# A change to a kernel

A Trainium2 kernel in raw Bass. Each change is traced through the code before it is run; then its result is given, and at the end why.

## The inputs

From the reference program:

~~~python
kernel_name = 'mk_flamingo_gated_d1_seqx_r4_0db451'
~~~

The reference program's inputs, by name, type and shape:

~~~text
x: float32 [4, 1024, 256]
ctx_1024: float32 [4, 77, 256]
itok_BxS_0_511: int32 [4, 1024]
g_xattn: float32 [1]
g_ffn: float32 [1]
L0_xattn_Wq: float32 [256, 256]
L0_xattn_Wkv: float32 [512, 256]
L0_xattn_Wo: float32 [256, 256]
L0_ffn_W_in: float32 [256, 1024]
L0_ffn_b_in: float32 [1024]
L0_ffn_W_out: float32 [1024, 256]
L0_ffn_b_out: float32 [256]
~~~

## The kernel

This version passes the check below. Parts that the changes do not touch are left out, as marked.

~~~python
from contextlib import ExitStack
import concourse.bass as bass
from concourse import mybir
P = 128
ALU = mybir.AluOpType
ACT = mybir.ActivationFunctionType
AX = mybir.AxisListType
F32 = mybir.dt.float32
F16 = mybir.dt.float16
# ... lines 10 to 16 stand in the diff
A_LEVELS = 32767.0
NEG = -3.4028234663852886e38
POW2_BITS = 0x7F800000
HALF_TOP = 16384.0
def flamingo_kernel(nc, x, ctx_kv, seg, g_xattn, g_ffn, w_q, w_kv, w_o, w_in, b_in, w_out, b_out, out):
    NB, LQ, D = x.shape
# ... lines 23 to 27 left out
    C = D // P
    FC = F // P
    TB = LQ // P
    NT = NB * TB
    NP = NT // 2
    NG = NT // 4
    GT = 4 * P
    SCALE = float(HD) ** -0.5
    with ExitStack() as ctx:
        def sem(name):
            return ctx.enter_context(nc.semaphore(name))
        base = (nc.sbuf_base + 63) // 64 * 64
        size = {F32: 4, I32: 4, F16: 2, BF16: 2, I16: 2}
        class Region:
            def __init__(self, start, length):
                self.at, self.end = start, start + length
            def put(self, name, shape, dt):
                n = size[dt]
                for d in shape[1:]:
                    n *= d
                off = (self.at + 31) // 32 * 32
                self.at = off + n
                assert self.at <= self.end, (name, self.at - self.end)
                return nc.alloc_sbuf_tensor_at(name, shape, dt, offset=off)
        HID = FC * GT * 4 * NG
# ... lines 53 to 65 stand in the diff
        win8 = keep_r.put("win8", [P, C, F], F16)
        wout8 = keep_r.put("wout8", [P, FC, D], F16)
        ident = keep_r.put("ident", [P, P], F32)
        ident16 = keep_r.put("ident16", [P, P], F16)
        neg = keep_r.put("neg", [P, NT, KW], F32)
# ... lines 71 to 76 left out
        amax_wout = keep_r.put("amax_wout", [P, FC], F32)
        sc_win = keep_r.put("sc_win", [P, FC], F32)
        sc_wout = keep_r.put("sc_wout", [P, FC], F32)
        rel_wout = keep_r.put("rel_wout", [P, FC], F32)
        top_wout = keep_r.put("top_wout", [P, 3], F32)
# ... lines 82 to 90 stand in the diff
        woT = a_r.put("woT", [P, C, D], F32)
        def pair(name, shape, dt=F32):
            return [a_r.put(f"{name}{i}", shape, dt) for i in range(2)]
        xT, q = pair("xT", [P, C, 2 * P]), pair("q", [P, 2, D])
        prod, vsel = pair("prod", [P, KW, D]), pair("vsel", [P, KW, D])
        o, oT, xn2 = pair("o", [P, 2, D]), pair("oT", [P, C, 2 * P]), pair("xn2", [P, 2, D])
# ... lines 97 to 101 left out
        mv, ve, rstd, nbias = pair("mv", [P, 2, 2]), pair("ve", [P, 2]), pair("rstd", [P, 2]), pair("nbias", [P, 2])
# ... lines 103 to 112 left out
        wout_ld = pre2_r.put("wout_ld", [P, FC, D], F32)
        w_i16 = pre2_r.put("w_i16", [P, FC, D], I16)
        win_f16 = pre2_r.put("win_f16", [P, FC, D], F16)
        seg_t = keep_r.put("seg_t", [P, NT], I32)
        seg_f = keep_r.put("seg_f", [P, NT], F32)
        jo = keep_r.put("jo", [U, KW], F32)
        kvp = keep_r.put("kvp", [U, 4, NB], F32)
# ... lines 120 to 126 stand in the diff
        y = [c_r.put(f"y{i}", [P, 4, D], F32) for i in range(2)]
        bank01 = ctx.enter_context(nc.psum_tensor("bank01", [P, 1024], F32))
        bank23 = ctx.enter_context(nc.psum_tensor("bank23", [P, 1024], F32))
        bank45 = ctx.enter_context(nc.psum_tensor("bank45", [P, 1024], F32))
        bank67 = ctx.enter_context(nc.psum_tensor("bank67", [P, 1024], F32))
        wide = [bank01, bank23, bank45, bank67]
        ps_k, ps_v = bank01, bank23
        ps_t, ps_q = bank45[:, 0:512], bank45[:, 512:1024]
        ps_o, ps_y = bank67[:, 0:512], bank67[:, 512:1024]
        s_x = [sem(f"x_loaded{b}") for b in range(NB)]
        s_ctx, s_wkv, s_segb, s_segt = sem("ctx_loaded"), sem("wkv_loaded"), [sem(f"segb_loaded{b}") for b in range(NB)], sem("segt_loaded")
        s_wq, s_wo, s_win, s_wout = sem("wq_loaded"), sem("wo_loaded"), sem("win_loaded"), sem("wout_loaded")
        s_small, s_gate = sem("bin_loaded"), sem("gates_bout_loaded")
        s_ident0, s_ident, s_jo = sem("ident_zeroed"), sem("ident_ready"), sem("jo_ready")
        s_const = sem("consts_ready")
# ... lines 142 to 144 left out
        s_wqTp, s_wqT, s_woTp, s_woT = sem("wqT_in_psum"), sem("wqT_ready"), sem("woT_in_psum"), sem("woT_ready")
# ... lines 146 to 148 left out
        s_wout8, s_rel = sem("wout8_ready"), sem("wout_row_ratio")
# ... lines 150 to 153 left out
        s_mv, s_ve, s_rstd, s_nb = sem("mean_var_ready"), sem("var_eps_ready"), sem("rstd_ready"), sem("norm_bias_ready")
        s_wqc = sem("wq_centred")
        s_xTp, s_xT = sem("xT_in_psum"), sem("xT_ready")
        s_qp, s_q = sem("q_in_psum"), sem("q_ready")
        s_kp, s_prod, s_red = sem("k_in_psum"), sem("qk_products"), sem("scores_summed")
        s_masked, s_smax, s_shift = sem("scores_masked"), sem("score_max"), sem("scores_shifted")
        s_exp, s_ssum, s_srec, s_p = sem("exp_ready"), sem("exp_sum"), sem("exp_sum_inv"), sem("probs_ready")
        s_vp, s_vc2 = sem("v_in_psum"), sem("v_copied")
        s_pv, s_pv2, s_o = sem("pv_products"), sem("pv_halves"), sem("o_tile_ready")
        s_oTp, s_oT, s_yp, s_x1 = sem("oT_in_psum"), sem("oT_ready"), sem("attn_out_in_psum"), sem("x1_ready")
# ... lines 164 to 180 stand in the diff
        out_d = out.rearrange("b (p t) d -> b p t d", p=P)
        kv_ap = [((bank23, bank67)[b // 2], b % 2 * 512) for b in range(NB)]
        ON_ACT = (3, FC - 1)
        BIN_AT = NB * U
        def by_dve(f):
            return f - sum(a < f for a in ON_ACT)
        def first(u, n):
            return not isinstance(u, int) or u >= n
        block = ctx.enter_context(nc.Block())
        @block.sync
        def _(sp):
            sp.dma_start(ctx_ld[0:LKV, :, :], ctx_kv.rearrange("b j d -> j b d")).then_inc(s_ctx, 16)
            sp.dma_start(wkv_ld[:], w_kv.rearrange("(c p) d -> p c d", p=P)).then_inc(s_wkv, 16)
            sp.dma_start(xres[:, 0:TB, :], x_d[0]).then_inc(s_x[0], 16)
            sp.dma_start(wo_ld[:], w_o.rearrange("(c p) d -> p c d", p=P)).then_inc(s_wo, 16)
            sp.dma_start(win_ld[:], w_in.rearrange("(c p) f -> p c f", p=P)).then_inc(s_win, 16)
            for b in range(1, NB):
                sp.dma_start(seg_i[:, b * LQ:(b + 1) * LQ], seg[b].partition_broadcast(U)).then_inc(s_segb[b], 16)
# ... lines 199 to 209 stand in the diff
        @block.gpsimd
# ... lines 211 to 216 stand in the diff
            for m in (ident, ident16):
                pool.affine_select(out=m[:], in_=m[:], compare_op=ALU.not_equal, fill=1.0, base=0,
                                   pattern=[[-1, P]], channel_multiplier=1).then_inc(s_ident, 1)
            pool.iota(jo[:], pattern=[[1, KW]], base=0, channel_multiplier=1,
                      allow_small_or_imprecise_dtypes=True).then_inc(s_jo, 1)
            def inv_std1(b):
                at = slice(b * TB, (b + 1) * TB)
                pool.wait_ge(s_mv1, b + 1)
                pool.tensor_tensor(ve1[:, at], mv1[:, at, 1], consts[:, 0:TB], ALU.add).then_inc(s_ve1, 1)
                pool.wait_ge(s_ve1, b + 1)
                pool.tensor_tensor(rstd1[:, at], ve1[:, at], consts[:, TB:2 * TB], ALU.pow).then_inc(s_rstd1, 1)
            def inv_std2(u, k):
                pool.wait_ge(s_mv, u + 1)
                if u >= 2:
                    pool.wait_ge(s_nb, u - 1)
                    pool.wait_ge(s_xn2, u - 1)
                pool.tensor_tensor(ve[k][:], mv[k][:, :, 1], consts[:, 0:2], ALU.add).then_inc(s_ve, 1)
                pool.wait_ge(s_ve, u + 1)
                pool.tensor_tensor(rstd[k][:], ve[k][:], consts[:, TB:TB + 2], ALU.pow).then_inc(s_rstd, 1)
            def weigh_v(u, k, t):
# ... lines 237 to 240 left out
                pool.tensor_tensor(v3, v3, pr[k][:, t].rearrange("p o h -> p (o h)").unsqueeze(2).broadcast_to([P, KW * H, HD]),
                                   ALU.mult).then_inc(s_pv, 1)
                pool.wait_ge(s_pv, n + 1)
                pool.tensor_tensor(vsel[t][:, 0:2, :], vsel[t][:, 0:2, :], vsel[t][:, 2:4, :], ALU.add).then_inc(s_pv2, 1)
# ... lines 245 to 247 left out
                pool.tensor_tensor(o[k][:, t, :], vsel[t][:, 0, :], vsel[t][:, 1, :], ALU.add).then_inc(s_o, 1)
            def step(i, k):
                if 4 <= i < NP + 4:
                    inv_std2(i - 4, k)
                if 2 <= i < NP + 2:
# ... lines 253 to 285 stand in the diff
            act.dma_start(bin_ld[:], b_in.rearrange("(c p) -> c p", p=P)).then_inc(s_small, 16)
            act.dma_start(wq_ld[:], w_q.rearrange("(c p) d -> p c d", p=P)).then_inc(s_wq, 16)
            act.dma_start(seg_i[:, 0:LQ], seg[0].partition_broadcast(U)).then_inc(s_segb[0], 16)
            act.dma_start(seg_t[:].rearrange("p (b t) -> p b t", b=NB), seg.rearrange("b (p t) -> p b t", p=P)).then_inc(s_segt, 16)
# ... lines 290 to 298 left out
            copy(ctxT[:], bank67[:].rearrange("p (c n) -> p c n", c=C)[:, :, 0:NB * U]).then_inc(s_ctxT, 1)
# ... lines 300 to 302 left out
            def kv_high(b):
                act.wait_ge(s_kvscale, b // 2 + 1)
                t, c0 = kv_ap[b]
                act.activation(kvtab[:, b, 0, :], t[0:U, c0:c0 + 2 * D], ACT.Copy, scale=kvp[:, 2, b:b + 1]).then_inc(s_kvhi, 1)
            def round_win(hf):
                act.wait_ge(s_winsc, hf + 1)
# ... lines 309 to 312 left out
                act.wait_ge(s_winq, 2 * hf + 1)
                fs = slice(hf * FC // 2, (hf + 1) * FC // 2)
                copy(win_f16[:, fs, :], w_i16[:, fs, :]).then_inc(s_winq, 1)
            def norm2(u, k):
                if first(u, 2):
# ... lines 318 to 324 stand in the diff
            def evac_oT(u, k):
                act.wait_ge(s_oTp, u + 1)
                if first(u, 2):
                    act.wait_ge(s_yp, u - 1)
                copy(oT[k][:].rearrange("p c n -> p (c n)"), ps_o).then_inc(s_oT, 1)
            def copy_v(u, t):
                n = 2 * u + t
                act.wait_ge(s_vp, n + 1)
                if first(n, 2):
                    act.wait_ge(s_o, n - 1)
                copy(vsel[t][:].rearrange("p o d -> p (o d)"), ps_v[:]).then_inc(s_vc2, 1)
            def exp(u, k):
                act.wait_ge(s_shift, u + 1)
                act.activation(e[k][:].rearrange("p t o h -> p (t o h)"), s[k][:].rearrange("p t o h -> p (t o h)"),
                               ACT.Exp, scale=SCALE).then_inc(s_exp, 1)
            def evac_xn2T(u, k):
                act.wait_ge(s_xn2Tp, u + 1)
                hold(u)
                copy(xn2T[:, u // 2, :, k * 2 * P:(k + 1) * 2 * P], ps_t.rearrange("p (c n) -> p c n", c=C)).then_inc(s_xn2T, 1)
# ... lines 344 to 348 left out
            def evac_q(u, k):
# ... lines 350 to 352 left out
                act.wait_ge(s_rstd1, u // (TB // 2) + 1)
                for t in range(2):
                    ins = act.activation(q[k][:, t, :], ps_q[:, t * D:(t + 1) * D], ACT.Copy,
                                         scale=rstd1[:, 2 * u + t:2 * u + t + 1])
                ins.then_inc(s_q, 1)
            def keep_win8(hf):
                act.wait_ge(s_w8p, hf + 1)
                copy(win8[:, :, hf * F // 2:(hf + 1) * F // 2],
# ... lines 361 to 368 stand in the diff
                if on(3):
                    evac_oT(i - 3, 1 - k)
                if on(2) and i < NP + 1:
                    copy_v(i - 2, 1)
                if on(0):
                    evac_xT(i, k)
                if on(4):
                    norm2(i - 4, k)
                if on(0):
                    evac_q(i, k)
            evac_xT(0, 0)
            act.wait_ge(s_woTp, 1)
            copy(woT[:].rearrange("p c d -> p (c d)"), ps_y).then_inc(s_woT, 1)
# ... lines 382 to 384 left out
            act.wait_ge(s_gate, 48)
            act.activation(tanhs[:], gates[:], ACT.Tanh).then_inc(s_tanh, 1)
# ... lines 387 to 398 stand in the diff
            act.activation(qx[:, 6:7], consts[:, 0:1], ACT.Gelu)
            def gelu(g, k):
                for f in range(FC):
# ... lines 402 to 404 left out
                    act.activation(hidden[:, g, f, :], bank, ACT.Gelu, bias=bin_[:, f:f + 1],
                                   scale=zscale[:, f:f + 1]).then_inc(s_h, 1)
            with act.Fori(0, NG) as g:
                gelu(g, 0)
            act.wait_ge(s_qhs, 2)
            act.wait_ge(s_rel, 1)
            def round_h(g, k):
                for m in range(FC // 2):
                    n = g * (FC // 2) + m
# ... lines 414 to 420 stand in the diff
                        act.wait_ge(s_hq, n + 1)
                        if first(g, 1):
                            if f == FC - 1:
                                act.wait_ge(s_acc, g * 4)
                            else:
                                act.wait_ge(s_hused, (g - 1) * (FC - 1) + f + 1)
                        act.activation(hhi[f][:], hq[m][:, 1, :], ACT.Copy,
                                       scale=rel_wout[:, f:f + 1]).then_inc(s_hhia, 1)
            def scale_out(g, k):
                if first(g, 2):
                    act.wait_ge(s_stored[k], 8 * g - 8 * k)
                for t in range(4):
# ... lines 433 to 438 stand in the diff
                scale_out(g - 1, 1 - g % 2)
            with act.Fori(2, NG // 2) as j:
# ... lines 441 to 447 stand in the diff
            pe.wait_ge(s_ctx, 32)
            for b in range(NB):
                for c in range(C):
                    mm = pe.transpose(bank67[:, c * 512 + b * U:c * 512 + (b + 1) * U], ctx_ld[:, b, c * P:(c + 1) * P],
                                      ident[0:U, 0:U])
# ... lines 453 to 460 left out
            def weight_T(dst, ld, landed, n, done):
# ... lines 462 to 465 left out
                mm.then_inc(done, 1)
            pe.wait_ge(s_ctxT, 2)
            pe.wait_ge(s_wkvT, 1)
            def project_kv(b):
                t, c0 = kv_ap[b]
                for c in range(C):
                    mm = pe.matmul(t[0:U, c0:c0 + 2 * D], ctxT[:, c, b * U:(b + 1) * U], wkvT[:, c, :],
                                   start=(c == 0), stop=(c == C - 1))
                mm.then_inc(s_kv, 1)
# ... lines 475 to 477 left out
            def transpose_o(u, k):
                if u < NP - 1:
                    pe.wait_ge(s_o, 2 * u + 2)
                else:
                    pe.wait_ge(s_o, 2 * u + 1)
                    pe.wait_ge(s_olast, 1)
                if first(u, 1):
                    pe.wait_ge(s_oT, u)
                for t in range(2):
                    for c in range(C):
                        mm = pe.transpose(ps_o[:, c * 2 * P + t * P:c * 2 * P + (t + 1) * P], o[k][:, t, c * P:(c + 1) * P], ident[:])
                mm.then_inc(s_oTp, 1)
            def gather(dst, col, u, t, done):
# ... lines 491 to 497 left out
                mm.then_inc(done, 1)
# ... lines 499 to 503 left out
            def gather_v(u, t):
                n = 2 * u + t
                if first(n, 1):
                    pe.wait_ge(s_vc2, n)
                gather(ps_v, D, u, t, s_vp)
            def project(dst, src, w, done):
# ... lines 510 to 513 left out
                mm.then_inc(done, 1)
            def attn_out(u, k):
                pe.wait_ge(s_oT, u + 1)
                if first(u, 1):
                    pe.wait_ge(s_x1, u)
# ... lines 519 to 524 stand in the diff
                    pe.wait_ge(s_xT, u + 5)
                for t in range(2):
                    for c in range(C):
                        mm = pe.transpose(ps_t[:, c * 2 * P + t * P:c * 2 * P + (t + 1) * P], xn2[k][:, t, c * P:(c + 1) * P], ident[:])
                mm.then_inc(s_xn2Tp, 1)
            def transpose_x(u, k):
                pe.wait_ge(s_x[u // (TB // 2)], 16)
# ... lines 532 to 540 left out
            def queries(u, k):
                pe.wait_ge(s_xT, u + 1)
                if first(u, 1):
                    pe.wait_ge(s_q, u)
                project(ps_q, xT[k], wqT, s_qp)
            def step(i, k):
                on = lambda lag: lag <= i < NP + lag
                if on(2):
                    gather_v(i - 2, 0)
                if on(5):
                    transpose_xn2(i - 5, 1 - k)
                if on(3):
                    transpose_o(i - 3, 1 - k)
                if on(2):
                    gather_v(i - 2, 1)
                if on(1):
                    gather_k(i - 1, 1)
                if on(3):
                    attn_out(i - 3, 1 - k)
                if on(0):
                    transpose_x(i, k)
                    gather_k(i, 0)
                    queries(i, k)
# ... lines 564 to 569 left out
            def win_back(hf):
                pe.wait_ge(s_winq, 2 * hf + 2)
                w8p = bank67[:, hf * 512:(hf + 1) * 512].bitcast(F16).rearrange("p (c f) -> p c f", c=C)
                for f in range(FC // 2):
                    for c in range(C):
                        mm = pe.transpose(w8p[:, c, f * P:(f + 1) * P], win_f16[:, hf * (FC // 2) + f, c * P:(c + 1) * P], ident16[:])
                mm.then_inc(s_w8p, 1)
            transpose_x(0, 0)
# ... lines 578 to 611 stand in the diff
                    n = g * FC + f
                    if first(n, FC):
                        pe.wait_ge(s_h, g * FC + f - FC + 1)
                    bank = wide[f // 2 % 4][:, (f % 2) * 512:(f % 2) * 512 + GT]
# ... lines 616 to 621 stand in the diff
                    mm.then_inc(s_z, 1)
            expand(0, 0)
            expand(1, 1)
            with pe.Fori(1, NG // 2) as j:
# ... lines 626 to 631 stand in the diff
                    pe.wait_ge(s_ys, 4 * g - 4)
                for f in range(FC):
                    for r, part in enumerate((hhi, hlo)):
# ... lines 635 to 640 left out
                        for t in range(4):
# ... lines 642 to 644 left out
                            if f == FC - 1 and r == 1:
                                mm.then_inc(s_acc, 1)
# ... lines 647 to 654 left out
        def _(dve):
            chain = [0]
            def link(ins):
                chain[0] += 1
                ins.then_inc(s_vc, 1)
                dve.wait_ge(s_vc, chain[0])
# ... lines 661 to 674 left out
            def stats2(u, k):
                dve.wait_ge(s_x1, u + 1)
                for t in range(2):
                    ins = dve.bn_stats(bn2[k][:, t, :], xres[:, 2 * u + t, :])
                ins.then_inc(s_bn2, 1)
            def aggregate(u, k):
                dve.wait_ge(s_bn2, u + 1)
                if u >= 2:
                    dve.wait_ge(s_nb, u - 1)
                for t in range(2):
                    ins = dve.bn_aggr(mv[k][:, t, :], bn2[k][:, t, :])
                ins.then_inc(s_mv, 1)
            def norm_bias(u, k):
                dve.wait_ge(s_rstd, u + 1)
                if u >= 2:
                    dve.wait_ge(s_xn2, u - 1)
                for t in range(2):
                    ins = dve.tensor_scalar(nbias[k][:, t:t + 1], mv[k][:, t, 0:1], rstd[k][:, t:t + 1], -1.0, ALU.mult, ALU.mult)
                ins.then_inc(s_nb, 1)
# ... lines 694 to 711 left out
            def mask(u, k):
                s3 = s[k][:].rearrange("p t o h -> p (t o) h")
                dve.wait_ge(s_red, 2 * u + 2)
                dve.tensor_tensor(s3, s3, neg[:, bass.ds(2 * u, 2), :].rearrange("p t o -> p (t o)").unsqueeze(2)
                                  .broadcast_to([P, 2 * KW, H]), ALU.add).then_inc(s_masked, 1)
# ... lines 717 to 723 left out
            def exp_sum(u, k):
                dve.wait_ge(s_exp, u + 1)
                dve.tensor_reduce(ssum[k][:], e[k][:].rearrange("p t o h -> p t h o"), AX.X, ALU.add).then_inc(s_ssum, 1)
            def inv_sum(u, k):
                dve.wait_ge(s_ssum, u + 1)
                dve.reciprocal(srec[k][:], ssum[k][:]).then_inc(s_srec, 1)
            def probs(u, k):
                dve.wait_ge(s_srec, u + 1)
                if first(u, 2):
                    dve.wait_ge(s_pv, 2 * u - 2)
                dve.tensor_tensor(pr[k][:], e[k][:], srec[k][:].unsqueeze(2).broadcast_to([P, 2, KW, H]),
                                  ALU.mult).then_inc(s_p, 1)
            def weigh_last(u, k):
                dve.wait_ge(s_vp, 2 * NP)
                dve.wait_ge(s_p, NP)
                dve.tensor_tensor(prod[1][:].rearrange("p o (h d) -> p (o h) d", h=H), ps_v[:].rearrange("p (n d) -> p n d", d=HD),
                                  pr[k][:, 1].rearrange("p o h -> p (o h)").unsqueeze(2).broadcast_to([P, KW * H, HD]),
                                  ALU.mult).then_inc(s_lastpv, 1)
                dve.wait_ge(s_lastpv, 1)
                dve.wait_ge(s_oTp, u - 1)
                dve.tensor_reduce(o[k][:, 1, :], prod[1][:].rearrange("p o d -> p d o"), AX.X, ALU.add).then_inc(s_olast, 1)
            def residual(u, k):
                xv = xres[:, bass.ds(2 * u, 2), :].rearrange("p t d -> p (t d)")
                dve.wait_ge(s_yp, u + 1)
                hold(u)
                dve.scalar_tensor_tensor(out=xv, in0=ps_y, scalar=tanhs[:, 0:1], in1=xv, op0=ALU.mult,
                                         op1=ALU.add).then_inc(s_x1, 1)
            def largest(u, k):
                dve.wait_ge(s_xn2, u + 1)
                hold(u)
                dve.tensor_reduce(xmax[:, bass.ds(u, 1)], xn2[k][:].rearrange("p t d -> p (t d)"), AX.X, ALU.max,
                                  apply_absolute_value=True).then_inc(s_xmax, 1)
            def step(i, k):
                on = lambda lag: not isinstance(i, int) or lag <= i < NP + lag
# ... lines 758 to 773 left out
                    qk_sum(i - 1, 1 - k, 1)
                if i == NP + 1:
                    weigh_last(i - 2, k)
                if on(5):
                    largest(i - 5, 1 - k)
                if on(1):
                    mask(i - 1, 1 - k)
                if on(3):
                    residual(i - 3, 1 - k)
                if on(1):
                    score_max(i - 1, 1 - k)
                    shift(i - 1, 1 - k)
            def clamp_seg(b):
                dve.wait_ge(s_segb[b], 16)
                link(dve.tensor_scalar(seg_b[:, b * LQ:(b + 1) * LQ].rearrange("u (t p) -> u t p", t=TB),
                                       seg_i[:, b * LQ:(b + 1) * LQ].rearrange("u (p t) -> u t p", t=TB),
# ... lines 790 to 795 left out
            def kv_scales(b):
                v = slice(b, b + 2)
                dve.wait_ge(s_kv, b + 2)
                link(dve.tensor_reduce(kvp[:, 0, v], kv_ap[b][0][0:U, :].rearrange("u (b n) -> u b n", b=2), AX.X, ALU.max,
                                       apply_absolute_value=True))
# ... lines 801 to 803 left out
                dve.reciprocal(kvp[:, 2, v], kvp[:, 3, v]).then_inc(s_kvscale, 1)
                dve.wait_ge(s_kvscale, b // 2 + 1)
            def kv_low(b):
                dve.wait_ge(s_kvhi, b + 1)
# ... lines 808 to 818 stand in the diff
            dve.wait_ge(s_wkvTp, 1)
            dve.tensor_copy(wkvT[:].rearrange("p c e -> p (c e)"), bank45[:]).then_inc(s_wkvT, 1)
# ... lines 821 to 829 left out
            link(dve.tensor_scalar(seg_f[:], seg_t[:], 0.0, None, ALU.max))
            for off in range(KW):
                ins = dve.tensor_scalar(neg[:, :, off], seg_f[:], float(off), NEG, ALU.is_lt, ALU.mult)
            ins.then_inc(s_neg, 1)
# ... lines 834 to 839 stand in the diff
            clamp_seg(1)
# ... lines 841 to 872 stand in the diff
                hold(g)
                dve.tensor_reduce(hmax[:, bass.ds(g * (FC // 2) + m, 1)], hidden[:, g, 2 * m:2 * m + 2, :], AX.XY, ALU.max,
# ... lines 875 to 901 stand in the diff
                for k in range(2):
# ... lines 903 to 917 stand in the diff
                if first(g, 1):
                    dve.wait_ge(s_hused, (g - 1) * (FC - 1) + f + 1)
                dve.tensor_scalar(hhi[f][:], hq[f // 2][:, f % 2, :], rel_wout[:, f:f + 1], None,
                                  ALU.mult).then_inc(s_hhi, 1)
            def low(g, f):
# ... lines 923 to 926 left out
                dve.scalar_tensor_tensor(out=hlo[f][:], in0=hq[f // 2][:, f % 2, :], scalar=rel_wout[:, f:f + 1],
                                         in1=hhi[f][:], op0=ALU.mult, op1=ALU.subtract).then_inc(s_hlo, 1)
# ... lines 929 to 933 left out
                low(g, FC - 1)
# ... lines 935 to 940 stand in the diff
    import numpy as _np
# ... lines 942 to 954 left out
~~~

## The check

Each version is built for the chip and then run in the instruction-level simulator with its race detector on. The run must end, and the outputs must be finite and agree with the reference within bounds. A version can fail by a data race, a semaphore race, a deadlock, NaN or inf, wrong values, a read of memory that it has not written, or a refusal by the build. The simulator fills memory that was never written with NaN and refuses most reads of bytes that still belong to an earlier tile. The race detector takes semaphore waits and drains, with what follows from them, as order. Queue order serves between TensorE's matmuls and transposes, except in the row-tile case below; on another engine it does not order a compute instruction's write after an earlier compute instruction's read, whatever the distance. It also counts as data races, when nothing orders them, two engines on one PSUM bank and 32-partition quadrant, reads included; two matmuls from different row tiles of one tiling mode into one bank and quadrant; and two Pool instructions in which different Q7 cores both read or both write the same 16 partitions, the cores being counted from each operand's start partition. A wait on an engine's compute instruction covers its earlier compute instructions. Most reads of SBUF or PSUM bytes last written under another tensor's name are refused, padding included.

## Change 1, to the kernel above

~~~diff
--- before.py
+++ after.py
@@ -10,7 +10,6 @@
 BF16 = mybir.dt.bfloat16
 I16 = mybir.dt.int16
 I32 = mybir.dt.int32
-RMAX = bass.bass_isa.ReduceOp.max
 LN_EPS = 1e-5
 AMAX_FLOOR = 1e-8
 W_LEVELS = 127.0
@@ -53,13 +52,14 @@
         SLOT = HID // NG
         XN2T = C * NT * P * 4
         RES = NT * D * 4
+        KEEP = 13824
         hid_r = Region(base, HID)
         a_r = Region(base, HID - XN2T)
         x2_r = Region(base + HID - XN2T, XN2T)
         pre_r = Region(base + HID - XN2T, XN2T)
-        keep_r = Region(base + HID, RES + 12800)
-        bc_r = Region(base + HID + RES + 12800, nc.sbuf_usable_end - (base + HID + RES + 12800))
-        pre2_r = Region(base + HID + RES + 12800, nc.sbuf_usable_end - (base + HID + RES + 12800))
+        keep_r = Region(base + HID, RES + KEEP)
+        bc_r = Region(base + HID + RES + KEEP, nc.sbuf_usable_end - (base + HID + RES + KEEP))
+        pre2_r = Region(base + HID + RES + KEEP, nc.sbuf_usable_end - (base + HID + RES + KEEP))
         hidden = hid_r.put("hidden", [P, NG, FC, GT], F32)
         xn2T = x2_r.put("xn2T", [P, NG, C, GT], F32)
         xres = keep_r.put("xres", [P, NT, D], F32)
@@ -82,9 +82,11 @@
         zscale = keep_r.put("zscale", [P, FC], F32)
         qx = keep_r.put("qx", [P, 8], F32)
         qh = keep_r.put("qh", [P, 8], F32)
-        hmax = keep_r.put("hmax", [P, NG * FC // 2], F32)
+        hmax = keep_r.put("hmax", [P, NG * FC // 2 + 1], F32)
         xmax = keep_r.put("xmax", [P, NP], F32)
         consts = keep_r.put("consts", [P, 16], F32)
+        ones = keep_r.put("ones", [P, P], F32)
+        diag = keep_r.put("diag", [P, P], F32)
         onehot = a_r.put("onehot", [U, KW, NT * P], BF16)
         kvtab = a_r.put("kvtab", [U, NB, 2, 2 * D], F16)
         wqT = a_r.put("wqT", [P, C, D], F32)
@@ -120,7 +122,7 @@
         xr = [bc_r.put(f"xr{i}", [P, C, GT], I16) for i in range(2)]
         xhi = [bc_r.put(f"xhi{i}", [P, C, GT], F16) for i in range(2)]
         xlo = [bc_r.put(f"xlo{i}", [P, C, GT], F16) for i in range(2)]
-        c_r = Region(base + HID + RES + 12800, nc.sbuf_usable_end - (base + HID + RES + 12800))
+        c_r = Region(base + HID + RES + KEEP, nc.sbuf_usable_end - (base + HID + RES + KEEP))
         hq = [c_r.put(f"hq{i}", [P, 2, GT], I16) for i in range(FC // 2)]
         hhi = [c_r.put(f"hhi{i}", [P, GT], F16) for i in range(FC)]
         hlo = [c_r.put(f"hlo{i}", [P, GT], F16) for i in range(FC)]
@@ -164,17 +166,18 @@
         s_xn2, s_xn2Tp, s_xn2T = sem("xn2_ready"), sem("xn2T_in_psum"), sem("xn2T_ready")
         s_xmax = sem("xn2_max")
         s_pace = [sem("pace_vector"), sem("pace_scalar")]
-        s_xall, s_qxr, s_qxs = sem("x_amax_row"), sem("x_amax_all"), sem("x_scale_ready")
+        s_xall, s_qxr, s_qxs = sem("x_amax_diagonal"), sem("x_amax_in_psum"), sem("x_scale_ready")
         s_bias = sem("bout_scaled")
         s_xr, s_xhi, s_xq = sem("x_rounded"), sem("x_hi_ready"), sem("x_quantised")
         s_z, s_h, s_hm = sem("z_in_psum"), sem("hidden_ready"), sem("hidden_pair_max")
-        s_hall, s_qhr, s_qhs = sem("h_amax_row"), sem("h_amax_all"), sem("h_scale_ready")
-        s_lib, s_lastpv, s_olast = sem("reduce_library_loaded"), sem("last_pv_products"), sem("last_o_tile_ready")
-        s_wrow, s_wall = sem("wout_amax_row"), sem("wout_amax_all")
+        s_hall, s_qhr, s_qhs = sem("h_amax_diagonal"), sem("h_amax_in_psum"), sem("h_scale_ready")
+        s_lastpv, s_olast = sem("last_pv_products"), sem("last_o_tile_ready")
+        s_wrow, s_wall = sem("wout_amax_diagonal"), sem("wout_amax_in_psum")
         s_x1b = sem("x1_with_bias")
+        s_hq0, s_xn2b = sem("first_hidden_half_rounded"), sem("last_xn2_tile_ready")
         s_hq, s_hhi, s_hlo = sem("hidden_rounded"), sem("hidden_hi_ready"), sem("hidden_lo_ready")
         s_hused, s_acc, s_ys = sem("hidden_chunk_used"), sem("out_in_psum"), sem("out_scaled")
-        s_base = sem("residual_stored")
+        s_base, s_out = sem("residual_stored"), sem("last_group_ready")
         s_stored = [sem("stored_even"), sem("stored_odd")]
         s_last = [sem("last_half0_stored"), sem("last_half1_stored")]
         x_d = x.rearrange("b (p t) d -> b p t d", p=P)
@@ -199,11 +202,13 @@
             for b in range(1, NB):
                 sp.dma_start(xres[:, TB * b:TB * (b + 1), :], x_d[b]).then_inc(s_x[b], 16)
             sp.dma_start(wout_ld[:], w_out.rearrange("(c p) d -> p c d", p=P)).then_inc(s_wout, 16)
-            for g in range(NG):
+            for g in range(NG - 1):
                 b, t0 = g * 4 // TB, g * 4 % TB
                 sp.wait_ge(s_x1b, g + 1)
                 sp.dma_start(out_d[b, :, t0:t0 + 4, :], xres[:, 4 * g:4 * g + 4, :]).then_inc(s_base, 16)
-            sp.wait_ge(s_base, 16 * NG)
+            sp.wait_ge(s_out, 1)
+            sp.dma_start(out_d[NB - 1, :, TB - 4:TB - 2, :], y[(NG - 1) % 2][:, 0:2, :]).then_inc(s_last[0], 16)
+            sp.wait_ge(s_base, 16 * (NG - 1))
             for k in range(2):
                 sp.wait_ge(s_stored[k], 16 * ((NG - k) // 2))
                 sp.wait_ge(s_last[k], 16)
@@ -211,6 +216,7 @@
         def _(pool):
             pool.memset(ident[:], 0.0).then_inc(s_ident0, 1)
             pool.memset(ident16[:], 0.0).then_inc(s_ident0, 1)
+            pool.memset(ones[:], 1.0).then_inc(s_const, 1)
             pool.memset(consts[:, 0:TB], LN_EPS).then_inc(s_const, 1)
             pool.memset(consts[:, TB:2 * TB], -0.5).then_inc(s_const, 1)
             pool.wait_ge(s_ident0, 2)
@@ -253,33 +259,22 @@
                     weigh_v(i - 2, k, 0)
                     if i < NP + 1:
                         weigh_v(i - 2, k, 1)
-            pool.wait_ge(s_const, 2)
-            pool.partition_all_reduce(qx[:, 7:8], consts[:, 0:1], P, RMAX).then_inc(s_lib, 1)
+            pool.wait_ge(s_const, 3)
             inv_std1(0)
             for i in range(NP + 4):
                 if 4 <= i <= NB + 2:
                     inv_std1(i - 3)
                 step(i, i % 2)
-            pool.wait_ge(s_xall, 1)
-            pool.partition_all_reduce(qx[:, 1:2], qx[:, 0:1], P, RMAX).then_inc(s_qxr, 1)
-            pool.wait_ge(s_wrow, 1)
-            pool.partition_all_reduce(top_wout[:, 1:2], top_wout[:, 0:1], P, RMAX).then_inc(s_wall, 1)
             pool.wait_ge(s_bias, 1)
             for g in range(NG):
                 v = xres[:, 4 * g:4 * g + 4, :]
-                pool.wait_ge(s_xq, min(g + 2, NG))
+                pool.wait_ge(s_xq, min(g + 3, NG + 1))
                 pool.tensor_tensor(v, v, bout[:].unsqueeze(1).broadcast_to([P, 4, D]), ALU.add).then_inc(s_x1b, 1)
-            pool.wait_ge(s_hall, 1)
-            pool.partition_all_reduce(qh[:, 1:2], qh[:, 0:1], P, RMAX).then_inc(s_qhr, 1)
-            pool.wait_ge(s_base, 16 * NG)
+            pool.wait_ge(s_base, 16 * (NG - 1))
             for g in range(NG - 1):
                 b, t0 = g * 4 // TB, g * 4 % TB
                 pool.wait_ge(s_ys, 4 * g + 4)
                 pool.dma_start(out_d[b, :, t0:t0 + 4, :], y[g % 2][:], accum_op=ALU.add).then_inc(s_stored[g % 2], 16)
-            for hf in range(2):
-                pool.wait_ge(s_ys, 4 * NG - 2 + 2 * hf)
-                pool.dma_start(out_d[NB - 1, :, TB - 4 + 2 * hf:TB - 2 + 2 * hf, :],
-                               y[(NG - 1) % 2][:, 2 * hf:2 * hf + 2, :], accum_op=ALU.add).then_inc(s_last[hf], 16)
         @block.scalar
         def _(act):
             act.dma_start(ctx_ld[LKV:U, :, :], ctx_kv[:, LKV - 1, :].partition_broadcast(U - LKV)).then_inc(s_ctx, 16)
@@ -318,7 +313,7 @@
                     act.wait_ge(s_xn2Tp, u - 1)
                     act.wait_ge(s_xmax, u - 1)
                 act.wait_ge(s_nb, u + 1)
-                for t in range(2):
+                for t in range(2 if u < NP - 1 else 1):
                     ins = act.activation(xn2[k][:, t, :], xres[:, 2 * u + t, :], ACT.Identity,
                                          bias=nbias[k][:, t:t + 1], scale=rstd[k][:, t:t + 1])
                 ins.then_inc(s_xn2, 1)
@@ -361,8 +356,11 @@
                      bank67[:, hf * 512:(hf + 1) * 512].bitcast(F16).rearrange("p (c f) -> p c f", c=C)).then_inc(s_w8, 1)
             def step(i, k):
                 on = lambda lag: lag <= i < NP + lag
+                if i == NP + 1:
+                    copy_v(i - 2, 0)
                 if on(2):
                     exp(i - 2, k)
+                if on(2) and i < NP + 1:
                     copy_v(i - 2, 0)
                 if on(5):
                     evac_xn2T(i - 5, 1 - k)
@@ -387,12 +385,16 @@
             step(1, 1)
             kv_high(2)
             kv_high(3)
-            for i in range(2, NP + 3):
+            for i in range(2, NP + 2):
                 step(i, i % 2)
+            evac_oT(NP - 1, 1)
+            evac_xn2T(NP - 3, 1)
+            norm2(NP - 2, 0)
             round_win(0)
-            step(NP + 3, 1)
+            norm2(NP - 1, 1)
+            evac_xn2T(NP - 2, 0)
             keep_win8(0)
-            step(NP + 4, 0)
+            evac_xn2T(NP - 1, 1)
             round_win(1)
             keep_win8(1)
             act.wait_ge(s_qxs, 1)
@@ -414,7 +416,8 @@
                     if first(n, FC // 2):
                         act.wait_ge(s_hlo, 2 * n + 2 - FC)
                         hold(g)
-                    act.activation(hq[m][:], hidden[:, g, 2 * m:2 * m + 2, :], ACT.Copy,
+                    c0 = 1 if isinstance(g, int) and n == 0 else 0
+                    act.activation(hq[m][:, c0:2, :], hidden[:, g, 2 * m + c0:2 * m + 2, :], ACT.Copy,
                                    scale=qh[:, 3:4]).then_inc(s_hq, 1)
                     f = 2 * m + 1
                     if f in ON_ACT:
@@ -433,6 +436,7 @@
                     act.wait_ge(s_acc, g * 4 + t + 1)
                     bank = wide[2 * k + t // 2][:, (t % 2) * 512:(t % 2) * 512 + D]
                     act.activation(y[k][:, t, :], bank, ACT.Copy, scale=qh[:, 5:6]).then_inc(s_ys, 1)
+            act.activation(hq[0][:, 0, :], hidden[:, 0, 0, :], ACT.Copy, scale=qh[:, 3:4]).then_inc(s_hq0, 1)
             round_h(0, 0)
             for g in range(1, 4):
                 round_h(g, g % 2)
@@ -441,7 +445,8 @@
                 for k in range(2):
                     round_h(2 * j + k, k)
                     scale_out(2 * j + k - 1, 1 - k)
-            scale_out(NG - 1, 1)
+            act.wait_ge(s_out, 2)
+            act.dma_start(out_d[NB - 1, :, TB - 2:TB, :], y[(NG - 1) % 2][:, 2:4, :]).then_inc(s_last[1], 16)
         @block.tensor
         def _(pe):
             pe.wait_ge(s_ident, 2)
@@ -519,6 +524,8 @@
                 project(ps_y, oT[k], woT, s_yp)
             def transpose_xn2(u, k):
                 pe.wait_ge(s_xn2, u + 1)
+                if u == NP - 1:
+                    pe.wait_ge(s_xn2b, 1)
                 if isinstance(u, int) and u + 5 > NP:
                     pe.wait_ge(s_xn2T, u)
                 else:
@@ -578,34 +585,50 @@
             weight_T(ps_y, wo_ld, s_wo, 16, s_woTp)
             pe.wait_ge(s_wqT, 1)
             queries(0, 0)
+            pe.wait_ge(s_woT, 1)
+            project_kv(2)
             pe.wait_ge(s_oh, 1)
             pe.wait_ge(s_kvlo, 2)
             gather_k(0, 0)
+            project_kv(3)
             step(1, 1)
-            pe.wait_ge(s_woT, 1)
-            project_kv(2)
-            project_kv(3)
+            def spread(psum, ready, done):
+                pe.wait_ge(ready, 1)
+                pe.matmul(psum, ones[:], diag[:], start=True, stop=True).then_inc(done, 1)
+            pe.wait_ge(s_const, 3)
+            spread(ps_v[:, 0:P], s_wrow, s_wall)
+            pe.wait_ge(s_rel, 1)
             step(2, 0)
             pe.wait_ge(s_kvlo, NB)
-            for i in range(3, NP + 2):
+            for i in range(3, NP + 1):
                 if 4 <= i <= NB + 1:
                     pe.wait_ge(s_oh, i - 2)
                 step(i, i % 2)
+            gather_v(NP - 1, 0)
+            transpose_xn2(NP - 4, 0)
+            gather_v(NP - 1, 1)
             pe.wait_ge(s_win, 16)
             pe.wait_ge(s_prod, 2 * NP)
             win_T(0)
+            transpose_o(NP - 2, 0)
+            attn_out(NP - 2, 0)
+            transpose_o(NP - 1, 1)
+            attn_out(NP - 1, 1)
+            transpose_xn2(NP - 3, 1)
             pe.wait_ge(s_lastpv, 1)
             win_T(1)
-            step(NP + 2, 0)
-            step(NP + 3, 1)
+            transpose_xn2(NP - 2, 0)
             pe.wait_ge(s_oT, NP)
             win_back(0)
-            step(NP + 4, 0)
+            transpose_xn2(NP - 1, 1)
             pe.wait_ge(s_x1, NP)
+            pe.wait_ge(s_q, NP)
+            spread(ps_q[:, 0:P], s_xall, s_qxr)
             win_back(1)
             pe.wait_ge(s_xn2T, NP)
             def expand(g, k):
-                pe.wait_ge(s_xq, g + 1)
+                if first(g, 1):
+                    pe.wait_ge(s_xq, g + 2)
                 for f in range(FC):
                     if isinstance(g, int) and g == 0 and f % (FC // 2) == 0:
                         pe.wait_ge(s_w8, 2 * f // FC + 1)
@@ -616,6 +639,8 @@
                     at = 0
                     for c in range(C):
                         for part in (xhi, xlo):
+                            if isinstance(g, int) and g == 0 and f == 0:
+                                pe.wait_ge(s_xhi if part is xhi else s_xq, c + 1)
                             mm = pe.matmul(bank, win8[:, c, f * P:(f + 1) * P], part[k][:, c, :],
                                            start=(at == 0), stop=(at == 2 * C - 1))
                             at += 1
@@ -626,6 +651,7 @@
                 for k in range(2):
                     expand(2 * j + k, k)
             pe.wait_ge(s_h, NG * FC)
+            spread(bank01[:, 0:P], s_hall, s_qhr)
             pe.wait_ge(s_wout8, 1)
             def contract(g, k):
                 if first(g, 2):
@@ -808,11 +834,13 @@
                 t, c0 = kv_ap[b]
                 dve.scalar_tensor_tensor(out=kvtab[:, b, 1, :], in0=t[0:U, c0:c0 + 2 * D], scalar=kvp[:, 2, b:b + 1],
                                          in1=kvtab[:, b, 0, :], op0=ALU.mult, op1=ALU.subtract).then_inc(s_kvlo, 1)
-            def win_scales(hf):
+            def win_amax(hf):
                 v = slice(hf * FC // 2, (hf + 1) * FC // 2)
                 dve.wait_ge(s_winTp, hf + 1)
                 link(dve.tensor_reduce(amax_win[:, v], wide[hf][:].rearrange("p (f d) -> p f d", f=FC // 2), AX.X, ALU.max,
                                        apply_absolute_value=True))
+            def win_levels(hf):
+                v = slice(hf * FC // 2, (hf + 1) * FC // 2)
                 link(dve.tensor_scalar(amax_win[:, v], amax_win[:, v], AMAX_FLOOR, None, ALU.max))
                 link(dve.reciprocal(sc_win[:, v], amax_win[:, v]))
                 dve.tensor_scalar(sc_win[:, v], sc_win[:, v], W_LEVELS, None, ALU.mult).then_inc(s_winsc, 1)
@@ -834,6 +862,20 @@
             dve.wait_ge(s_neg, 1)
             step(1, 1)
             kv_scales(2)
+            def top_of(psum, ready, out):
+                dve.wait_ge(ready, 1)
+                link(dve.tensor_reduce(out, psum, AX.X, ALU.max))
+            dve.wait_ge(s_wout, 16)
+            dve.wait_ge(s_ident, 2)
+            link(dve.tensor_reduce(amax_wout[:], wout_ld[:], AX.X, ALU.max, apply_absolute_value=True))
+            link(dve.tensor_scalar(amax_wout[:], amax_wout[:], AMAX_FLOOR, None, ALU.max))
+            link(dve.tensor_reduce(top_wout[:, 0:1], amax_wout[:], AX.X, ALU.max))
+            dve.tensor_scalar(diag[:], ident[:], top_wout[:, 0:1], None, ALU.mult).then_inc(s_wrow, 1)
+            link(dve.reciprocal(sc_wout[:], amax_wout[:]))
+            link(dve.tensor_scalar(sc_wout[:], sc_wout[:], W_LEVELS, None, ALU.mult))
+            top_of(ps_v[:, 0:P], s_wall, top_wout[:, 1:2])
+            link(dve.reciprocal(top_wout[:, 2:3], top_wout[:, 1:2]))
+            dve.tensor_scalar(rel_wout[:], amax_wout[:], top_wout[:, 2:3], None, ALU.mult).then_inc(s_rel, 1)
             step(2, 0)
             kv_low(2)
             kv_low(3)
@@ -841,32 +883,63 @@
             make_onehot(1)
             dve.wait_ge(s_tanh, 1)
             step(3, 1)
-            for i in range(4, NP + 2):
+            for i in range(4, NP + 1):
                 if i <= NB + 2:
                     stats1(i - 3)
                 step(i, i % 2)
                 if i <= NB + 1:
                     clamp_seg(i - 2)
                     make_onehot(i - 2)
-            win_scales(0)
-            step(NP + 2, 0)
-            step(NP + 3, 1)
-            win_scales(1)
-            step(NP + 4, 0)
+            stats2(NP - 3, 1)
+            exp_sum(NP - 1, 1)
+            aggregate(NP - 3, 1)
+            inv_sum(NP - 1, 1)
+            probs(NP - 1, 1)
+            norm_bias(NP - 3, 1)
+            weigh_last(NP - 1, 1)
+            largest(NP - 4, 0)
+            residual(NP - 2, 0)
+            stats2(NP - 2, 0)
+            aggregate(NP - 2, 0)
+            win_amax(0)
+            win_levels(0)
+            norm_bias(NP - 2, 0)
+            largest(NP - 3, 1)
+            residual(NP - 1, 1)
+            stats2(NP - 1, 1)
+            aggregate(NP - 1, 1)
+            win_amax(1)
+            norm_bias(NP - 1, 1)
+            dve.wait_ge(s_nb, NP)
+            dve.wait_ge(s_xn2Tp, NP - 2)
+            dve.tensor_scalar(xn2[1][:, 1, :], xres[:, 2 * NP - 1, :], rstd[1][:, 1:2], nbias[1][:, 1:2], ALU.mult,
+                              ALU.add).then_inc(s_xn2b, 1)
+            largest(NP - 2, 0)
+            win_levels(1)
+            dve.wait_ge(s_xn2b, 1)
+            largest(NP - 1, 1)
             dve.wait_ge(s_xmax, NP)
-            dve.tensor_reduce(qx[:, 0:1], xmax[:], AX.X, ALU.max).then_inc(s_xall, 1)
+            link(dve.tensor_reduce(qx[:, 0:1], xmax[:], AX.X, ALU.max))
+            dve.tensor_scalar(diag[:], ident[:], qx[:, 0:1], None, ALU.mult).then_inc(s_xall, 1)
             dve.tensor_scalar(bout[:], bout[:], tanhs[:, 1:2], None, ALU.mult).then_inc(s_bias, 1)
-            dve.wait_ge(s_qxr, 1)
+            top_of(ps_q[:, 0:P], s_qxr, qx[:, 1:2])
             link(dve.tensor_scalar(qx[:, 2:3], qx[:, 1:2], AMAX_FLOOR, 1.0 / A_LEVELS, ALU.max, ALU.mult))
             link(dve.reciprocal(qx[:, 3:4], qx[:, 2:3]))
+            def quantise_first():
+                for c in range(C):
+                    dve.tensor_scalar(xr[0][:, c, :], xn2T[:, 0, c, :], qx[:, 3:4], None, ALU.mult).then_inc(s_xr, 1)
+                    dve.wait_ge(s_xr, c + 1)
+                    dve.tensor_copy(xhi[0][:, c, :], xr[0][:, c, :]).then_inc(s_xhi, 1)
+                    dve.wait_ge(s_xhi, c + 1)
+                    dve.tensor_tensor(xlo[0][:, c, :], xr[0][:, c, :], xhi[0][:, c, :], ALU.subtract).then_inc(s_xq, 1)
             def quantise_x(g, k):
                 if first(g, 2):
                     dve.wait_ge(s_z, (g - 1) * FC)
                     hold(g)
                 dve.tensor_scalar(xr[k][:], xn2T[:, g, :, :], qx[:, 3:4], None, ALU.mult).then_inc(s_xr, 1)
-                dve.wait_ge(s_xr, g + 1)
+                dve.wait_ge(s_xr, g + 2)
                 dve.tensor_copy(xhi[k][:], xr[k][:]).then_inc(s_xhi, 1)
-                dve.wait_ge(s_xhi, g + 1)
+                dve.wait_ge(s_xhi, g + 2)
                 dve.tensor_tensor(xlo[k][:], xr[k][:], xhi[k][:], ALU.subtract).then_inc(s_xq, 1)
             def hidden_max(g, m):
                 dve.wait_ge(s_h, g * FC + 2 * m + 2)
@@ -875,27 +948,19 @@
                                   apply_absolute_value=True).then_inc(s_hm, 1)
             def stage_b(g, k, last=False):
                 for m in range(FC // 2):
-                    hidden_max(g, m)
+                    if not (isinstance(g, int) and g == NG - 1 and m == FC // 2 - 1):
+                        hidden_max(g, m)
                 if not last:
                     quantise_x(g + 2, k)
-            quantise_x(0, 0)
+            quantise_first()
             link(dve.tensor_scalar(qx[:, 4:5], qx[:, 2:3], 1.0 / W_LEVELS, None, ALU.mult))
             dve.tensor_scalar(zscale[:], amax_win[:], qx[:, 4:5], None, ALU.mult).then_inc(s_qxs, 1)
             quantise_x(1, 1)
-            dve.wait_ge(s_wout, 16)
-            link(dve.tensor_reduce(amax_wout[:], wout_ld[:], AX.X, ALU.max, apply_absolute_value=True))
-            link(dve.tensor_scalar(amax_wout[:], amax_wout[:], AMAX_FLOOR, None, ALU.max))
-            dve.tensor_reduce(top_wout[:, 0:1], amax_wout[:], AX.X, ALU.max).then_inc(s_wrow, 1)
-            link(dve.reciprocal(sc_wout[:], amax_wout[:]))
-            link(dve.tensor_scalar(sc_wout[:], sc_wout[:], W_LEVELS, None, ALU.mult))
             stage_b(0, 0)
             for f in range(FC):
                 ins = dve.tensor_scalar(w_i16[:, f, :], wout_ld[:, f, :], sc_wout[:, f:f + 1], None, ALU.mult)
             link(ins)
             dve.tensor_copy(wout8[:], w_i16[:]).then_inc(s_wout8, 1)
-            dve.wait_ge(s_wall, 1)
-            link(dve.reciprocal(top_wout[:, 2:3], top_wout[:, 1:2]))
-            dve.tensor_scalar(rel_wout[:], amax_wout[:], top_wout[:, 2:3], None, ALU.mult).then_inc(s_rel, 1)
             link(dve.tensor_scalar(qh[:, 4:5], top_wout[:, 1:2], tanhs[:, 1:2], 1.0 / W_LEVELS, ALU.mult, ALU.mult))
             stage_b(1, 1)
             with dve.Fori(1, NG // 2 - 1) as j:
@@ -903,15 +968,22 @@
                     stage_b(2 * j + k, k)
             stage_b(NG - 2, 0, last=True)
             stage_b(NG - 1, 1, last=True)
-            dve.wait_ge(s_hm, NG * FC // 2)
-            dve.tensor_reduce(qh[:, 0:1], hmax[:], AX.X, ALU.max).then_inc(s_hall, 1)
-            dve.wait_ge(s_qhr, 1)
+            for hf in range(2):
+                dve.wait_ge(s_h, NG * FC - 1 + hf)
+                dve.tensor_reduce(hmax[:, NG * FC // 2 - 1 + hf:NG * FC // 2 + hf], hidden[:, NG - 1, FC - 2 + hf, :], AX.X, ALU.max,
+                                  apply_absolute_value=True).then_inc(s_hm, 1)
+            dve.wait_ge(s_hm, NG * FC // 2 + 1)
+            link(dve.tensor_reduce(qh[:, 0:1], hmax[:], AX.X, ALU.max))
+            dve.tensor_scalar(diag[:], ident[:], qh[:, 0:1], None, ALU.mult).then_inc(s_hall, 1)
+            top_of(bank01[:, 0:P], s_qhr, qh[:, 1:2])
             link(dve.tensor_scalar(qh[:, 2:3], qh[:, 1:2], AMAX_FLOOR, 1.0 / A_LEVELS, ALU.max, ALU.mult))
             dve.reciprocal(qh[:, 3:4], qh[:, 2:3]).then_inc(s_qhs, 1)
             dve.tensor_scalar(qh[:, 5:6], qh[:, 2:3], qh[:, 4:5], None, ALU.mult).then_inc(s_qhs, 1)
             dve.wait_ge(s_rel, 1)
             def high(g, f):
-                if f % 2 == 0:
+                if isinstance(g, int) and g == 0 and f == 0:
+                    dve.wait_ge(s_hq0, 1)
+                elif f % 2 == 0 or isinstance(g, int) and g == 0 and f == 1:
                     dve.wait_ge(s_hq, g * (FC // 2) + f // 2 + 1)
                 if f in ON_ACT:
                     return
@@ -935,6 +1007,14 @@
             split_h(0)
             with dve.Fori(1, NG) as g:
                 split_h(g)
+            dve.wait_ge(s_stored[(NG - 1) % 2], 16 * (NG // 2 - 1))
+            for hf in range(2):
+                dve.wait_ge(s_acc, 4 * (NG - 1) + 2 * hf + 2)
+                k = (NG - 1) % 2
+                acc = wide[2 * k + hf][:].rearrange("p (t n) -> p t n", t=2)[:, :, 0:D]
+                dve.scalar_tensor_tensor(out=y[k][:, 2 * hf:2 * hf + 2, :], in0=acc, scalar=qh[:, 5:6],
+                                         in1=xres[:, 4 * (NG - 1) + 2 * hf:4 * (NG - 1) + 2 * hf + 2, :], op0=ALU.mult,
+                                         op1=ALU.add).then_inc(s_out, 1)
 _INS = ["x", "ctx_1024", "itok_BxS_0_511", "g_xattn", "g_ffn", "L0_xattn_Wq", "L0_xattn_Wkv", "L0_xattn_Wo",
         "L0_ffn_W_in", "L0_ffn_b_in", "L0_ffn_W_out", "L0_ffn_b_out"]
 def kernel(**inputs):
~~~

### Trace

Step 1. The hunks, in order.
- `RMAX` goes. `KEEP = 13824` replaces 12800 in keep_r, bc_r, pre2_r and c_r.
- hmax gains a column; `ones` and `diag` are new.
- Semaphores: s_lib goes; s_hq0, s_xn2b and s_out come.
- SP: base stores cover groups 0..NG-2; SP stores half 0 of the last group from y.
- Pool: a memset of ones; the four `partition_all_reduce` calls and the last accumulating stores go; s_xq thresholds rise by one.
- Act: norm2 of the last u does one tile; copy_v(NP-1,0) moves ahead of exp; the tail is unrolled; the first hq half is split off; scale_out(NG-1) goes; Act stores half 1.
- PE: project_kv moves; `spread` writes ps_v, ps_q and bank01; the tail is unrolled; expand(0) waits per c.
- DVE: win_scales is split; wout maxima come early; the tail is unrolled; quantise_first, split maxima and a final scale-and-add into y are added.

Step 2. Sizes. C=2 and D=256 follow from ps_o, and FC=8 from wide[hf]. NG=8, NT=32, NP=16, NB=4 and TB=8 fit the region sums and are used as the working case. `ones` and `diag` take 512 bytes each, matching the 1024 added to KEEP. hmax grows from 32 to 33 floats, 32 bytes more after rounding. The full keep_r sum needs lines 71-76, which are left out. c_r needs 8192 for each of hq, hhi, hlo and y: 32768. With about 208 KiB usable and 177664 spent before c_r, about 2560 remain before the base offset; no overflow can be shown.

Step 3. Does `spread` compute the maximum? ones.T @ diag puts diagonal entry j in column j of every partition; a maximum over X is then global. All operands are absolute maxima. `ones` is ready by `pe.wait_ge(s_const, 3)`, ident by `dve.wait_ge(s_ident, 2)`. Each later diag write follows a `top_of` wait on the preceding matmul. Sound.

Step 4. Banks for the three spreads. ps_v is bank23, holding kv 0 and 1; `pe.wait_ge(s_kvlo, 2)` precedes it, and kv_low itself waits s_kvhi. gather_v in step(2) comes after `pe.wait_ge(s_rel, 1)`, which follows the DVE read. ps_q is the second bank of bank45, released by `pe.wait_ge(s_q, NP)`. expand reaches it only after s_xhi, later on DVE than top_of. bank01 is free by `s_h >= NG*FC`; the first contract matmul needs hidden halves made after s_qhr. No conflict.

Step 5. project_kv(2) and (3) write both halves of bank67. ps_y's earlier contents are released by `pe.wait_ge(s_woT, 1)`; step(1) uses neither half. step(3) follows `s_kvlo >= NB`. DVE reaches s_wrow after kv_scales(2), whose s_kv 4 PE has already issued. No cycle there.

Step 6. Tail at NP=16. PE: gather_v(15,0), transpose_xn2(12), gather_v(15,1), win_T(0), o and y of 14 and 15, transpose_xn2(13), win_T(1). Act step 17 copies v first, so s_vc2 reaches 31 and gather_v(15,1) runs; exp(15) then gives s_exp 16. DVE stats2(13) needs s_x1 14, from residual(13) in step 16. weigh_last needs s_vp 32 and s_p 16, both available. Act evac_oT(15) needs s_oTp 16, which needs s_olast, then proceeds. round_win(0) needs s_winsc 1, set before norm_bias(14). Hence norm2(15), evac(14), keep_win8(0), and evac(15) after win_back(0). No loop appears.

Step 7. Can DVE's xn2[1][:,1,:] write pass its own read in largest(13)? `dve.wait_ge(s_nb, NP)` waits on norm_bias(15), later in the same queue, and so covers it. `s_xn2Tp >= 14` covers PE's read. rstd and nbias are waited. Both consumers wait s_xn2b. Closed.

Step 8. Quantise counts. quantise_first gives s_xr, s_xhi and s_xq 2 each. For g=1 the count is 3=g+2; for g=7 it is 9=NG+1. expand's g+2 and Pool's min(g+3, NG+1) agree. expand(0) at f=0 waits s_xhi and s_xq at c+1, for c=0 and 1.

Step 9. Hidden maxima. stage_b gives 31 increments, the halves two, and the wait asks 33; columns 31 and 32 fit. hq[0] half 0 uses s_hq0 and half 1 uses s_hq 1; high(0,1) waits the latter. s_rel now arrives early, but Act also waits `s_qhs >= 2`, which covers DVE's reads of wout_ld and w_i16.

Step 10. The last group. Banks wide[2] and wide[3] match t=0,1 and t=2,3; s_acc asks 30 and 32. One PSUM and one SBUF tensor make a legal DVE input pair. y[1] is free by s_stored[1] at 48, after the stores of groups 1, 3 and 5. s_last gets 16 in each half. qh[:,5:6] is ordered through Act's s_qhs wait and s_hq.

Step 11. The same instruction reads `xres[:, 4 * (NG - 1) + 2 * hf:...]`. Who last writes those bytes? Pool's `pool.tensor_tensor(v, v, bout..., ALU.add).then_inc(s_x1b, 1)` at g=7 makes s_x1b 8. What waits for 8? SP's loop is now range(7), so its largest wait is s_x1b 7, and s_base 112 covers additions 1..7 only. DVE waits s_stored and s_acc, and no printed DVE line names s_x1b. In the old code SP waited for 8 before storing that group.

Step 12. Does s_stored close it? Those DMAs are issued by Pool after the g=7 addition in program order, and complete on their own queue. Pool waits s_base 112 and s_ys before issuing; neither follows from addition 8. The stated rule is that a wait on an engine's compute instruction covers its earlier compute instructions, but this increment is posted by a DMA. The Trainium skill's GPSIMD page says one Pool instruction's completion does not hold back the next: completion gates only whoever waits on its semaphore. So issuing the DMA does not prove the addition landed. The PE and Act chains rest on s_h and s_qhs, not on s_x1b. The addition finishes far earlier in time, so values would be right, yet the write and read remain unordered. The one doubt is whether the detector counts a Pool-issued DMA as covering earlier Pool work.

Step 13. Weighing. Counts, banks and tail order close. The exposed access is DVE's read of the last group's xres against Pool's eighth bias addition, with no printed wait on s_x1b 8. The forecast is a data race, with some chance that the Pool DMA chain is taken as order.

Verdict before the run: it fails with a data race (chance of passing: 41 in 100).

### Result

The version failed with a data race.

~~~text
RaceCondition: Single-core race (core 0)
READ(xres_51) without proper synchronization with prior op WRITE(xres_51) which is Pool instruction #154, but this READ is only synchronized with Pool instructions through #153.
Prior Instruction I-585 :  PL TensorTensor wait:S[x_quantised]>=9 out=[dt.float32@xres_51_set+7168:[[8192, 128], [1, 1024]]] in=[dt.float32@xres_51_set+7168:[[8192, 128], [1, 1024]], dt.float32@bout_57_set:[[256, 128], [0, 4], [1, 256]]] op=AluOpType.add  update:S[x1_with_bias]++1
Current Instruction I-4396 : DVE TensorScalarPtr wait:S[out_in_psum]>=30 out=[dt.float32@y1_164_set:[[1024, 128], [1, 512]]] in=[dt.float32@bank45_set:[[1024, 128], [512, 2], [1, 256]], dt.float32@qh_70_set+5:[[8, 128], [1, 1]], dt.float32@xres_51_set+7168:[[8192, 128], [1, 512]]] op0=AluOpType.mult reverse0=False op1=AluOpType.add reverse1=False apply_transpose=False is_tensor_scalar_addr=False is_scalar_tensor_tensor=True is_tensor_tensor_scan=False negate_second_output=False  update:S[last_group_ready]++1
~~~

## Trying a fix

Step 11 found this: Pool #154, I-585, is the addition for g=7 after `x_quantised` 9, and I-4396 is the final DVE read at `out_in_psum` 30. DVE needs a wait for `s_x1b` at NG before that loop.

~~~diff
--- before.py
+++ after.py
@@ -1008,4 +1008,5 @@
             with dve.Fori(1, NG) as g:
                 split_h(g)
+            dve.wait_ge(s_x1b, NG)
             dve.wait_ge(s_stored[(NG - 1) % 2], 16 * (NG // 2 - 1))
             for hf in range(2):
~~~

Pool alone raises `s_x1b`, once for each of NG additions, so NG is its final count and covers the reads of both halves. The eighth addition needs only `s_bias` and `s_xq` at NG+1, both raised earlier on DVE, so no cycle arises. No space is added. The remaining risk is a race in the final stores or in left-out lines that this message hid; the counts for `y`, `s_stored` and `s_last` hold. Chance of passing: 90 in 100.

The patched version passed the check.

The pass confirms that the eighth addition was the missing order and that no further race, deadlock or wrong value shows in the check; the patched version was not run on a chip. The patch cures the fault and adds only the wait that the read needs, giving up no part of the change. `pool.wait_ge(s_x1b, NG)` before Pool's accumulating stores would be another place, since `s_stored` would then follow the addition (not run).

## Why change 1 failed

A reader on another engine is ordered after a compute write only by a wait that follows the last writer's completion; a wait on a DMA issued later from the writer's queue, with no wait on the writer and no drain before the issue, is not one, by the GPSIMD page's statement that completion gates only what waits on the instruction's semaphore. Before the change SP stored each group g only after `s_x1b` at g + 1, so at NG for the last group, and the last accumulating DMA waited for all of `s_base`.

The addition is issued before the accumulating stores that DVE awaits; stale data is unlikely in practice (not run).

The trace in hindsight. Steps 11 and 12 decided it, and both hold: the eighth addition had no waiter, and the Pool-issued DMA did not cover it. The message settles step 12's doubt, since `s_stored` carried no order for that addition, and so answers step 13's "some chance that the Pool DMA chain is taken as order". It also bears out NG = 8 of the working sizes in step 2, whose keep_r total rested on left-out lines. Step 6 closed the tail without a loop; the patched version's pass agrees for the check.

To carry over. When a consumer moves to another engine, list the waits that the removed consumer made, here `s_x1b` at NG, and see that a wait of the new reader follows the last writer's completion, directly or through a chain of waits and drains; a DMA issued later from the writer's queue gives that order for a compute write only if its issue waited for the writer or came after a drain of that engine.
